# A change to a kernel

A Trainium2 kernel in Tile for eight cores. Each change is traced through the code before it is run; then its result is given, and at the end why.

## The inputs

From the reference program:

~~~python
kernel_name = 'mk_flamingo_gated_d1_seqx_r4_f37d0c'
~~~

The reference program's inputs, by name, type and shape, before any split over the cores:

~~~text
x: bfloat16 [32, 128, 256]
ctx_1024: bfloat16 [32, 128, 256]
g_xattn: bfloat16 [1]
g_ffn: bfloat16 [1]
L0_xattn_w_q: bfloat16 [256, 256]
L0_xattn_b_q: bfloat16 [256]
L0_xattn_w_k: bfloat16 [256, 256]
L0_xattn_b_k: bfloat16 [256]
L0_xattn_w_v: bfloat16 [256, 256]
L0_xattn_b_v: bfloat16 [256]
L0_xattn_w_o: bfloat16 [256, 256]
L0_xattn_b_o: bfloat16 [256]
L0_ffn_W1: bfloat16 [8, 256, 1024]
L0_ffn_b1: bfloat16 [8, 1024]
L0_ffn_W2: bfloat16 [8, 1024, 256]
L0_ffn_b2: bfloat16 [8, 256]
L0_ffn_Wr: bfloat16 [256, 8]
L0_ffn_br: bfloat16 [8]
~~~

## The kernel

This version passes the check below.

~~~python
import concourse.bass as bass
import concourse.tile as tile
from concourse import mybir
from concourse.masks import make_identity
from concourse.libnrt import CoreAddress, get_dma_mask_from_physical, logical_to_physical_core_id
BF = mybir.dt.bfloat16
F32 = mybir.dt.float32
F16 = mybir.dt.float16
I32 = mybir.dt.int32
A = mybir.AluOpType
AF = mybir.ActivationFunctionType
AX = mybir.AxisListType
NEG = -1.0e30
def input_shard_spec():
    s8 = ("core_a", "core_b", "hbm")
    return {"x": (s8, None, None), "ctx_1024": (s8, None, None)}
def gather_to_rank0(tc, cc, out, every, ob):
    nc = tc.nc
    out_v = out.rearrange("(r b) s d -> b s r d", b=4)
    for arm in tc.SwitchCoreId([mybir.EngineType.Pool, mybir.EngineType.SP]):
        r = arm.logical % 8
        first = arm.logical - r
        me = int(arm) % 128
        if r:
            to = logical_to_physical_core_id(first, arm.node_id_4)
            addr = CoreAddress.from_physical(to)
            mask = get_dma_mask_from_physical(me, to)
            for b in range(4):
                cc.remote_dma(every[:, b, r], ob[:, b], remote_sem=cc.sems[b], pid=addr.pnc,
                              routing_id=addr.rid, dma_engine_mask=mask)
        else:
            cc.wait_entry_barrier(synchronizes=[])
            inc = sum(bin(get_dma_mask_from_physical(logical_to_physical_core_id(first + p, arm.node_id_4), me)
                          ).count("1") for p in range(1, 8))
            nc.sync.dma_start(out=out_v[0, :, 0], in_=ob[:, 0])
            for b in range(4):
                cc.wait_inc(cc.sems[b], inc, acquire=[every[:, b]])
                if b:
                    nc.sync.dma_start(out=out_v[b, :, 0], in_=ob[:, b])
                nc.sync.dma_start(out=out_v[b, :, 1:8], in_=every[:, b, 1:8])
def kernel(tc, ins, outs):
    nc = tc.nc
    out = outs[0]
    with (
        tc.tile_pool(name="cst", bufs=1) as cst,
        tc.tile_pool(name="big", bufs=1) as big,
        tc.tile_pool(name="wk", bufs=2) as wk,
    ):
        fr_cm = tc.tile_pool(name="fr", bufs=1)
        fr = fr_cm.__enter__()
        ps_cm = tc.tile_pool(name="ps", bufs=1, space=bass.MemoryType.PSUM)
        ps = ps_cm.__enter__()
        ET = mybir.EngineType
        wn = {k: cst.tile([128, 2, 256], BF, name=f"w{k}n") for k in "qkvo"}
        def load_w(eng, k):
            eng.dma_start(out=wn[k][:], in_=ins[f"L0_xattn_w_{k}"].rearrange("(t p) d -> p t d", p=128))
        load_w(nc.scalar, "k")
        xt = fr.tile([128, 4, 256], BF, name="xt")
        nc.sync.dma_start(out=xt[:], in_=ins["x"].rearrange("b s d -> s b d"))
        g0 = cst.tile([128, 2], BF, name="g0")
        nc.gpsimd.dma_start(out=g0[:, 0:1], in_=ins["g_xattn"][:].unsqueeze(0).to_broadcast([128, 1]))
        nc.gpsimd.dma_start(out=g0[:, 1:2], in_=ins["g_ffn"][:].unsqueeze(0).to_broadcast([128, 1]))
        cx = fr.tile([128, 4, 256], BF, name="cx")
        nc.sync.dma_start(out=cx[:], in_=ins["ctx_1024"].rearrange("b s d -> s b d"))
        mh = cst.tile([128, 4], F32, name="mh")
        nc.vector.memset(mh[:], -0.5)
        warm = cst.tile([128, 4], F32, name="warm")
        nc.scalar.activation(warm[:], mh[:], AF.Tanh)
        load_w(nc.scalar, "q")
        load_w(nc.scalar, "v")
        bqk = cst.tile([4, 2, 4, 16], BF, name="bqk")
        for j, k in enumerate("qk"):
            nc.sync.dma_start(out=bqk[:, j], in_=ins[f"L0_xattn_b_{k}"].rearrange("(m i d) -> m i d", m=4, i=4))
        load_w(nc.sync, "o")
        bor = cst.tile([1, 256], BF, name="bor")
        nc.sync.dma_start(out=bor[:], in_=ins["L0_xattn_b_o"][:].unsqueeze(0))
        bvc = cst.tile([128, 2], BF, name="bvc")
        nc.sync.dma_start(out=bvc[:], in_=ins["L0_xattn_b_v"].rearrange("(t p) -> p t", p=128))
        boc = cst.tile([128, 2], BF, name="boc")
        nc.sync.dma_start(out=boc[:], in_=ins["L0_xattn_b_o"].rearrange("(t p) -> p t", p=128))
        brb = cst.tile([128, 8], BF, name="brb")
        nc.sync.dma_start(out=brb[:], in_=ins["L0_ffn_br"][:].unsqueeze(0).to_broadcast([128, 8]))
        wr = cst.tile([128, 2, 8], BF, name="wr")
        nc.sync.dma_start(out=wr[:], in_=ins["L0_ffn_Wr"].rearrange("(t p) e -> p t e", p=128))
        w1 = [big.tile([128, 2, 1024], BF, name=f"w1_{e}") for e in range(8)]
        w2 = [big.tile([128, 8, 256], BF, name=f"w2_{e}") for e in range(8)]
        b1n = cst.tile([64, 128], BF, name="b1n")
        b2n = cst.tile([8, 256], BF, name="b2n")
        for e in range(8):
            nc.sync.dma_start(out=w1[e][:], in_=ins["L0_ffn_W1"][e].rearrange("(t p) h -> p t h", p=128))
            nc.sync.dma_start(out=w2[e][:], in_=ins["L0_ffn_W2"][e].rearrange("(c p) d -> p c d", p=128))
            if e == 0:
                nc.sync.dma_start(out=b1n[:], in_=ins["L0_ffn_b1"].rearrange("e (c p) -> (e c) p", p=128))
                nc.sync.dma_start(out=b2n[:], in_=ins["L0_ffn_b2"][:])
        kr = {ET.PE: {1: nc.tensor.to_reg(1)}, ET.Activation: {1: nc.scalar.to_reg(1)},
              ET.DVE: {k: nc.vector.to_reg(k) for k in (1, 2, 512)}}
        ident = cst.tile([128, 128], BF, name="ident")
        make_identity(nc, ident[:])
        bpad = cst.tile([4, 2, 4, 32], BF, name="bpad")
        wT = {}
        for k in "kq":
            wT[k] = cst.tile([128, 2, 16, 32], BF, name=f"w{k}T")
            nc.vector.memset(wT[k][:], 0.0)
        nc.vector.memset(bpad[:], 0.0)
        nc.vector.memset(bpad[:, 1, :, 16:17], 1.0)
        wT["v"] = cst.tile([128, 2, 256], BF, name="wvT")
        wT["o"] = cst.tile([128, 2, 256], BF, name="woT")
        NM = [fr.tile([128, 4, 4, 32], BF, name=f"NM{b}") for b in range(4)]
        nc.vector.memset(NM[0][:], 0.0)
        nc.vector.memset(NM[1][:], 0.0)
        ones = cst.tile([128, 128], BF, name="ones")
        crow = cst.tile([128, 256], BF, name="crow")
        row0 = cst.tile([128, 128], BF, name="row0")
        msk = big.tile([128, 5, 8], BF, name="msk")
        mk = cst.tile([128, 128], BF, name="mk")
        mk4 = mk[:].unsqueeze(1).to_broadcast([128, 4, 128])
        mkT = cst.tile([128, 128], BF, name="mkT")
        mkT4 = mkT[:].unsqueeze(1).to_broadcast([128, 4, 128])
        Va = [fr.tile([128, 16, 17], BF, name=f"Va{b}") for b in range(4)]
        io0 = cst.tile([128, 512], F16, name="io0")
        io1 = cst.tile([128, 512], F16, name="io1")
        ut = cst.tile([128, 128], BF, name="ut")
        pid_i = cst.tile([128, 1], F32, name="pid_i")
        AUX = cst.tile([128, 4, 136], BF, name="AUX")
        Ycat = big.tile([128, 2, 1536], BF, name="Ycat")
        RB = big.tile([128, 1536], BF, name="RB")
        xe_t = [big.tile([128, 3, 512], BF, name=f"xe{k}") for k in range(3)]
        ye_t = [big.tile([128, 2, 512], BF, name=f"ye{k}") for k in range(2)]
        tg = cst.tile([128, 2], F32, name="tg")
        cxT = fr.tile([128, 2, 512], BF, name="cxT")
        xnT = fr.tile([128, 2, 512], BF, name="xnT")
        QT = fr.tile([128, 4, 512], BF, name="QT")
        KT = fr.tile([128, 4, 512], BF, name="KT")
        qb = cst.tile([128, 2, 4], F32, name="qb")
        xn = fr.tile([128, 4, 256], BF, name="xn")
        x2 = big.tile([128, 4, 256], F32, name="x2")
        x2n = big.tile([128, 4, 256], BF, name="x2n")
        lg = big.tile([128, 4, 8], F32, name="lg")
        mx = big.tile([128, 4, 8], F32, name="mx")
        nws = cst.tile([128, 8], F32, name="nws")
        M = cst.tile([128, 2, 8], BF, name="M")
        wrg = cst.tile([128, 2, 8], BF, name="wrg")
        lgx = cst.tile([128, 4, 8], F32, name="lgx")
        mv1 = cst.tile([128, 4, 2], F32, name="mv1")
        rs1 = cst.tile([128, 4], F32, name="rs1")
        PTs = [fr.tile([128, 4, 4, 128], BF, name=f"PT{b}") for b in range(4)]
        def pool_constants():
            nc.gpsimd.memset(mk[:], 0.0)
            nc.gpsimd.affine_select(out=mk[:], in_=mk[:], compare_op=A.is_ge, fill=NEG, base=0,
                                    pattern=[[-1, 128]], channel_multiplier=1)
            for b in range(4):
                nc.gpsimd.memset(Va[b][:, :, 16:17], 1.0)
            nc.gpsimd.memset(ones[:], 1.0)
            nc.gpsimd.memset(crow[:], 0.0)
            nc.gpsimd.memset(row0[:], 0.0)
            nc.gpsimd.memset(row0[0:1], 1.0)
            nc.gpsimd.memset(mkT[:], 0.0)
            nc.gpsimd.affine_select(out=mkT[:], in_=mkT[:], compare_op=A.is_ge, fill=NEG, base=0,
                                    pattern=[[1, 128]], channel_multiplier=-1)
            nc.gpsimd.memset(NM[2][:], 0.0)
            nc.gpsimd.memset(NM[3][:], 0.0)
            nc.gpsimd.memset(msk[:, 4], 0.0)
            nc.gpsimd.iota(io0[:], pattern=[[1, 512]], base=0, channel_multiplier=0,
                           allow_small_or_imprecise_dtypes=True)
            nc.gpsimd.iota(io1[:], pattern=[[1, 512]], base=1, channel_multiplier=0,
                           allow_small_or_imprecise_dtypes=True)
            nc.gpsimd.affine_select(out=ut[:], in_=ones[:], compare_op=A.is_gt, fill=0.0, base=0,
                                    pattern=[[1, 128]], channel_multiplier=-1)
            nc.gpsimd.iota(pid_i[:], pattern=[[0, 1]], base=0, channel_multiplier=1,
                           allow_small_or_imprecise_dtypes=True)
            nc.gpsimd.memset(AUX[:], 0.0)
            nc.gpsimd.tensor_copy(AUX[:, :, 32:40], pid_i[:].unsqueeze(1).to_broadcast([128, 4, 8]))
            for j in range(4):
                nc.gpsimd.memset(AUX[:, j, 64:72], float(j))
            for t_ in xe_t:
                nc.gpsimd.memset(t_[:, 2], 0.0)
            for t_ in ye_t:
                nc.gpsimd.memset(t_[:], 0.0)
        def psum(shape, dt, nm, tag):
            return ps.tile(shape, dt, name=nm, tag=tag, bufs={"s": 4, "t": 2, "mm": 2}[tag])
        def rstd(rs, var, n):
            nc.vector.tensor_scalar(rs, var, 1e-5, None, A.add)
            nc.gpsimd.tensor_tensor(rs, rs, mh[:, 0:n], A.pow)
        def ln1_stats(h):
            st1 = wk.tile([128, 2, 6], F32, name="st1", tag="st1")
            j0 = 2 * h
            for j in range(2):
                nc.vector.bn_stats(st1[:, j], xt[:, j0 + j])
            for j in range(2):
                nc.vector.bn_aggr(mv1[:, j0 + j], st1[:, j])
            rstd(rs1[:, j0:j0 + 2], mv1[:, j0:j0 + 2, 1], 2)
        def ln1_apply(h):
            for j in (2 * h, 2 * h + 1):
                nc.vector.tensor_scalar(xn[:, j], xt[:, j], mv1[:, j, 0:1], rs1[:, j:j + 1], A.subtract, A.mult)
        def transpose_pair(src_ap, tag="mm"):
            pt = psum([128, 2, 2, 128], BF, "pt", tag)
            for dt in range(2):
                for j in range(2):
                    nc.tensor.transpose(pt[:, dt, j], src_ap[:, j, dt * 128:(dt + 1) * 128], ident[:])
            return pt
        def halves(dst, h):
            return dst[:, :, 256 * h:256 * h + 256].rearrange("p t (j c) -> p t j c", j=2)
        def heads_evict(k, pt):
            nc.scalar.copy(wT[k][:, :, :, 0:16], pt[:].rearrange("p t j (h d) -> p t (j h) d", d=16))
        def project(k, m, src, tag):
            p = psum([128, 512], F32, "p" + k, tag)
            for t in range(2):
                nc.tensor.matmul(p[:], wT[k][:, t, 4 * m:4 * m + 4], src[:, t], start=t == 0, stop=t == 1)
            return p
        sb, tb, pos_, pxs, st = {}, {}, {}, {}, {}
        def S(b, g):
            tok = slice(128 * b, 128 * b + 128)
            t_ = sb[b, g] = [psum([128, 4, 128], F32, "s", "s") for _ in range(2)]
            for ii in range(2):
                nc.tensor.matmul(t_[ii][:], ident[:], mk4, start=True, stop=False)
            for m in range(4):
                for ii in range(2):
                    r = slice(64 * g + 32 * ii, 64 * g + 32 * ii + 32)
                    nc.tensor.matmul(t_[ii][:, m], QT[r, m, tok], KT[r, m, tok], start=False, stop=m == 3)
        def R(b, i):
            nc.vector.tensor_reduce(NM[b][:, :, i, 16:17], sb[b, i // 2][i % 2][:], axis=AX.X, op=A.max,
                                    negate=True)
        def N(b):
            pn = sb[b, "n"] = psum([128, 4, 128], BF, "pn", "mm")
            for m in range(4):
                nc.tensor.transpose(pn[:, m], NM[b][:, m].rearrange("p i d -> p (i d)"), ident[:])
        def Q(b):
            q2 = sb[b, "q"] = wk.tile([128, 4, 128], BF, name="Q2")
            nc.vector.tensor_tensor(q2[:], sb[b, "n"][:], QT[:, :, 128 * b:128 * b + 128], A.add)
        def T0(b, g, tag):
            t_ = tb[b, g] = [psum([128, 4, 128], F32, "sT", tag) for _ in range(2)]
            for ii in range(2):
                nc.tensor.matmul(t_[ii][:], ident[:], mkT4, start=True, stop=False)
        def T(b, g):
            tok = slice(128 * b, 128 * b + 128)
            pre = (b, g) in tb
            t_ = tb[b, g] if pre else [psum([128, 4, 128], F32, "sT", "t") for _ in range(2)]
            tb[b, g] = t_
            for m in range(4):
                for ii in range(2):
                    r = slice(64 * g + 32 * ii, 64 * g + 32 * ii + 32)
                    nc.tensor.matmul(t_[ii][:, m], KT[r, m, tok], sb[b, "q"][r, m], start=not pre,
                                     stop=m == 3 if pre else True)
        def E(b, g):
            for ii in range(2):
                P = PTs[b][:, 2 * g + ii]
                nc.scalar.activation(P, tb[b, g][ii][:], AF.Exp)
                if b < 3:
                    nc.gpsimd.affine_select(out=P, in_=P, compare_op=A.is_ge, fill=0.0, base=0,
                                            pattern=[[0, 4], [1, 128]], channel_multiplier=-1)
        def V(b):
            po = pos_[b] = psum([128, 16, 17], F32, "po", "mm")
            for i in range(4):
                for m in range(4):
                    nc.tensor.matmul(po[:, 4 * m + i], PTs[b][:, i, m], Va[b][:, 4 * m + i], start=True, stop=True)
        def O(b):
            po = pos_[b]
            ri = wk.tile([128, 16], F32, name="ri")
            nc.vector.reciprocal(ri[:], po[:, :, 16])
            o = st[b, "O"] = wk.tile([128, 16, 16], BF, name="O")
            nc.vector.tensor_tensor(o[:], po[:, :, 0:16], ri[:].unsqueeze(2).to_broadcast([128, 16, 16]), A.mult)
        def P(b):
            o = st[b, "O"]
            pt = psum([128, 2, 128], BF, "ptO", "mm")
            for t in range(2):
                nc.tensor.transpose(pt[:, t], o[:, 8 * t:8 * t + 8].rearrange("p h d -> p (h d)"), ident[:])
            OT = st[b, "OT"] = wk.tile([128, 2, 128], BF, name="OT")
            nc.scalar.copy(OT[:], pt[:])
        def X0(b, tag):
            px = st[b, "px"] = psum([128, 256], F32, "px", tag)
            nc.tensor.matmul(px[:], ident[:], xt[:, b], start=True, stop=False)
            nc.tensor.matmul(px[:], row0[:], crow[:], start=False, stop=False)
        def X(b):
            OT, px = st[b, "OT"], st[b, "px"]
            for t in range(2):
                nc.tensor.matmul(px[:], OT[:, t], wT["o"][:, t], start=False, stop=t == 1)
            pl = st[b, "pl"] = psum([128, 8], F32, "pl", "mm")
            for t in range(2):
                nc.tensor.matmul(pl[:], OT[:, t], M[:, t], start=t == 0, stop=t == 1)
        def B(b):
            px = st[b, "px"]
            st2 = wk.tile([128, 6], F32, name="st2")
            mv2 = st[b, "mv"] = wk.tile([128, 2], F32, name="mv2")
            nc.vector.bn_stats(st2[:], px[:])
            nc.vector.bn_aggr(mv2[:], st2[:])
            rs2 = st[b, "rs"] = wk.tile([128, 1], F32, name="rs2")
            rstd(rs2[:], mv2[:, 1:2], 1)
            nc.vector.scalar_tensor_tensor(lg[:, b], nws[:], mv2[:, 0:1], lgx[:, b], A.mult, A.add)
            nc.vector.tensor_tensor(lg[:, b], lg[:, b], st[b, "pl"][:], A.add)
        def D(b):
            px, mv2, rs2 = st[b, "px"], st[b, "mv"], st[b, "rs"]
            nc.vector.scalar_tensor_tensor(lg[:, b], lg[:, b], rs2[:, 0:1], brb[:], A.mult, A.add)
            nc.vector.max(mx[:, b], lg[:, b])
            nc.vector.tensor_scalar(msk[:, b], lg[:, b], mx[:, b, 1:2], None, A.is_ge)
            nmr = wk.tile([128, 1], F32, name="nmr")
            nc.vector.scalar_tensor_tensor(nmr[:], mv2[:, 0:1], -1.0, rs2[:], A.mult, A.mult)
            nc.scalar.activation(x2n[:, b], px[:], AF.Identity, bias=nmr[:, 0:1], scale=rs2[:, 0:1])
            nc.scalar.copy(x2[:, b], px[:])
        def router_constants():
            pm = psum([128, 8, 8], F32, "pm", "mm")
            for t in range(2):
                for c in range(2):
                    nc.tensor.matmul(pm[:, t], wn["o"][:, c, 128 * t:128 * t + 128], wr[:, c], start=c == 0,
                                     stop=c == 1)
            for c in range(2):
                nc.tensor.matmul(pm[:, 2], ones[:], wr[:, c], start=c == 0, stop=c == 1)
            for b in range(4):
                for c in range(2):
                    nc.tensor.matmul(pm[:, 3 + b], xnT[:, c, 128 * b:128 * b + 128], wr[:, c], start=c == 0,
                                     stop=c == 1)
            nc.scalar.mul(M[:], pm[:, 0:2], tg[:, 0:1])
            nc.scalar.mul(wrg[:], wr[:], tg[:, 0:1])
            nc.vector.tensor_scalar(nws[:], pm[:, 2], -1.0, None, A.mult)
            sd1 = wk.tile([128, 4], F32, name="sd1")
            nc.vector.reciprocal(sd1[:], rs1[:])
            t1 = wk.tile([128, 4, 8], F32, name="t1")
            nc.vector.tensor_tensor(lgx[:], pm[:, 3:7], sd1[:].unsqueeze(2).to_broadcast([128, 4, 8]), A.mult)
            nc.vector.tensor_tensor(t1[:], nws[:].unsqueeze(1).to_broadcast([128, 4, 8]),
                                    mv1[:, :, 0:1].to_broadcast([128, 4, 8]), A.mult)
            nc.vector.tensor_tensor(lgx[:], lgx[:], t1[:], A.subtract)
        def router_constants2():
            pw_ = psum([128, 8], F32, "pw_", "mm")
            for t in range(2):
                nc.tensor.matmul(pw_[:], bvc[:, t:t + 1].to_broadcast([128, 128]), M[:, t], start=t == 0, stop=False)
            for c in range(2):
                nc.tensor.matmul(pw_[:], boc[:, c:c + 1].to_broadcast([128, 128]), wrg[:, c], start=False,
                                 stop=c == 1)
            nc.vector.tensor_tensor(lgx[:], lgx[:], pw_[:].unsqueeze(1).to_broadcast([128, 4, 8]), A.add)
        with tc.manual_schedule(engines={ET.PE, ET.Activation, ET.DVE}):
            for _ in range(6):
                pw0 = psum([128, 512], F32, "pw0", "t")
                nc.tensor.matmul(pw0[:], wT["k"][:, 0, 0:4], wT["k"][:, 0], start=True, stop=True)
            ln1_stats(0)
            ln1_stats(1)
            heads_evict("k", transpose_pair(wn["k"][:]))
            pool_constants()
            pc = [transpose_pair(cx[:, 2 * h:2 * h + 2]) for h in range(2)]
            nc.scalar.copy(halves(cxT[:], 0), pc[0][:])
            nc.vector.tensor_copy(halves(cxT[:], 1), pc[1][:])
            heads_evict("q", transpose_pair(wn["q"][:], "t"))
            nc.vector.tensor_copy(bpad[:, :, :, 0:16], bqk[:])
            pb0 = psum([128, 2, 4], BF, "pb0", "t")
            for j in range(2):
                nc.tensor.transpose(pb0[:, j], bpad[:, j].rearrange("p i d -> p (i d)"), ident[0:4, 0:4])
            ln1_apply(0)
            nc.vector.tensor_scalar(qb[:, 0], pb0[:, 0], 0.25, None, A.mult)
            nc.vector.tensor_copy(qb[:, 1], pb0[:, 1])
            ln1_apply(1)
            def k_evict(m, p, vec=False):
                if vec:
                    nc.vector.tensor_scalar(KT[:, m], p[:], qb[:, 1, m:m + 1], None, A.add)
                else:
                    nc.scalar.activation(KT[:, m], p[:], AF.Identity, bias=qb[:, 1, m:m + 1])
            def q_evict(m, p, vec):
                if vec:
                    nc.vector.tensor_scalar(QT[:, m], p[:], 0.25, qb[:, 0, m:m + 1], A.mult, A.add)
                else:
                    nc.scalar.activation(QT[:, m], p[:], AF.Identity, bias=qb[:, 0, m:m + 1], scale=0.25)
            k_evict(0, project("k", 0, cxT, "s"))
            pxn = [transpose_pair(xn[:, 0:2])]
            nc.vector.tensor_copy(halves(xnT[:], 0), pxn[0][:])
            k_evict(1, project("k", 1, cxT, "s"))
            pxn.append(transpose_pair(xn[:, 2:4]))
            nc.vector.tensor_copy(halves(xnT[:], 1), pxn[1][:])
            pwv = transpose_pair(wn["v"][:])
            nc.vector.tensor_copy(halves(wT["v"][:], 0), pwv[:])
            k_evict(2, project("k", 2, cxT, "s"))
            k_evict(3, project("k", 3, cxT, "s"), vec=True)
            for m in range(4):
                q_evict(m, project("q", m, xnT, "s" if m < 2 else "t"), m % 2 == 1)
            S(0, 0)
            S(0, 1)
            R(0, 0)
            R(0, 1)
            for b in range(4):
                pv = psum([128, 256], F32, "pv", "t")
                for t in range(2):
                    nc.tensor.matmul(pv[:], cxT[:, t, 128 * b:128 * b + 128], wT["v"][:, t], start=t == 0,
                                     stop=t == 1)
                nc.scalar.copy(Va[b][:, :, 0:16], pv[:].rearrange("p (h d) -> p h d", d=16))
            S(1, 0)
            R(0, 2)
            R(0, 3)
            nc.scalar.activation(tg[:], g0[:], AF.Tanh)
            N(0)
            S(1, 1)
            R(1, 0)
            Q(0)
            R(1, 1)
            T(0, 0)
            E(0, 0)
            S(2, 0)
            R(1, 2)
            R(1, 3)
            pwo = transpose_pair(wn["o"][:])
            nc.scalar.mul(halves(wT["o"][:], 0), pwo[:], tg[:, 0:1])
            T(0, 1)
            E(0, 1)
            N(1)
            S(2, 1)
            R(2, 0)
            Q(1)
            R(2, 1)
            T(1, 0)
            E(1, 0)
            pc0 = psum([1, 256], F32, "pc0", "mm")
            for t in range(2):
                nc.tensor.matmul(pc0[:], bvc[:, t:t + 1], wT["o"][:, t], start=t == 0, stop=t == 1)
            nc.vector.scalar_tensor_tensor(crow[0:1], bor[:], tg[0:1, 0:1], pc0[:], A.mult, A.add)
            S(3, 0)
            R(2, 2)
            T(1, 1)
            E(1, 1)
            R(2, 3)
            V(0)
            O(0)
            N(2)
            S(3, 1)
            R(3, 0)
            Q(2)
            P(0)
            T(2, 0)
            E(2, 0)
            R(3, 1)
            router_constants()
            V(1)
            X0(0, "s")
            X(0)
            R(3, 2)
            O(1)
            T(2, 1)
            E(2, 1)
            R(3, 3)
            P(1)
            X0(1, "s")
            router_constants2()
            N(3)
            T0(3, 0, "s")
            B(0)
            Q(3)
            T(3, 0)
            E(3, 0)
            X(1)
            T0(3, 1, "t")
            T(3, 1)
            E(3, 1)
            V(2)
            B(1)
            O(2)
            D(0)
            P(2)
            X0(2, "s")
            X0(3, "s")
            X(2)
            V(3)
            D(1)
            B(2)
            O(3)
            P(3)
            X(3)
            D(2)
            B(3)
            D(3)
        pp = ps.tile([128, 5, 8], F32, name="pp", tag="t", bufs=2)
        nc.tensor.matmul(pp[:], ones[:], msk[:, 4:5].to_broadcast([128, 5, 8]), start=True, stop=False)
        for i in range(4):
            nc.tensor.matmul(pp[:, i + 1:5], ones[:], msk[:, i:i + 1].to_broadcast([128, 4 - i, 8]),
                             start=False, stop=False, skip_group_check=True)
        nc.tensor.matmul(pp[:], ut[:], msk[:], start=False, stop=True)
        ci = big.tile([1, 2, 8], I32, name="ci")
        nc.vector.tensor_scalar(ci[:, 0], pp[0:1, 4], 1.0, None, A.max)
        pos1 = big.tile([128, 4, 8], F32, name="pos1")
        nc.vector.scalar_tensor_tensor(pos1[:], pp[:, 0:4], 1.0, msk[:, 0:4], A.add, A.mult)
        G0 = wk.tile([128, 4, 512], BF, name="G", tag="G", bufs=2)
        for j in range(4):
            nc.vector.tensor_scalar(G0[:, j], io1[:], pos1[:, j, 0:1], None, A.is_equal)
        cb = big.tile([1, 2, 8], F32, name="cb")
        nc.vector.tensor_copy(cb[:, 0], pp[0:1, 4])
        cum = big.tile([1, 8], F32, name="cum")
        nc.vector.tensor_tensor_scan(cum[:], ones[0:1, 0:8], cb[:, 0], 0.0, A.mult, A.add)
        nc.vector.tensor_tensor(cb[:, 1], cum[:], cb[:, 0], A.subtract)
        nc.vector.tensor_scalar(ci[:, 1], cb[:, 1], 1024.0, None, A.min)
        why = "counts and bases come from 0/1 masks over 512 tokens"
        _, cnts = nc.values_load_multi_w_load_instructions(
            ci[:, 0], engines=[ET.PE, ET.Activation, ET.DVE], min_val=1, max_val=512,
            skip_runtime_bounds_check_because=why)
        _, bases = nc.values_load_multi_w_load_instructions(
            ci[:, 1], engines=[ET.DVE], min_val=0, max_val=1024, skip_runtime_bounds_check_because=why)
        ew = big.tile([128, 4, 8], F32, name="ew")
        nc.vector.tensor_tensor(ew[:], lg[:], mx[:, :, 0:1].to_broadcast([128, 4, 8]), A.subtract)
        nc.scalar.activation(ew[:], ew[:], AF.Exp)
        nc.vector.tensor_tensor(ew[:], ew[:], msk[:, 0:4], A.mult)
        sm = big.tile([128, 4], F32, name="sm")
        nc.vector.tensor_reduce(sm[:], ew[:], axis=AX.X, op=A.add)
        nc.vector.reciprocal(sm[:], sm[:])
        nc.vector.tensor_scalar(sm[:], sm[:], tg[:, 1:2], None, A.mult)
        nc.vector.tensor_tensor(AUX[:, :, 0:8], ew[:], sm[:].unsqueeze(2).to_broadcast([128, 4, 8]), A.mult)
        pb1 = ps.tile([128, 64], BF, name="pb1", tag="mm", bufs=2)
        nc.tensor.transpose(pb1[:], b1n[:], ident[0:64, 0:64])
        b1T = cst.tile([128, 64], F32, name="b1T")
        nc.scalar.copy(b1T[:], pb1[:])
        ps_cm.__exit__(None, None, None)
        fr_cm.__exit__(None, None, None)
        bk_cm = tc.tile_pool(name="bk", bufs=1, reuse_waits="tile")
        bk = bk_cm.__enter__()
        ps2_cm = tc.tile_pool(name="ps2", bufs=1, space=bass.MemoryType.PSUM, reuse_waits="tile")
        ps = ps2_cm.__enter__()
        shp = {}
        def set_shapes(e):
            pr, ar, vr = nc.tensor.shape_register(e), nc.scalar.shape_register(e), nc.vector.shape_register(e)
            v2 = nc.vector.shape_register(8 + e)
            one = (kr[ET.DVE][1], kr[ET.DVE][1])
            n1, s5 = (kr[ET.DVE][1], cnts[e]), kr[ET.DVE][512]
            nc.vector.move_shape([vr, v2], [[n1, one, one, one], [n1, (s5, kr[ET.DVE][2]), one, one]])
            for eng, reg, et in ((nc.tensor, pr, ET.PE), (nc.scalar, ar, ET.Activation)):
                k1 = kr[et][1]
                eng.move_shape([reg], [[(k1, cnts[e]), (k1, k1), (k1, k1), (k1, k1)]])
            shp[e] = (pr, ar, vr, v2)
        hTs = {}
        def gather(e):
            set_shapes(e)
            pr, ar, vr, v2 = shp[e]
            G = wk.tile([128, 4, 512], BF, name="G", tag="G", bufs=2) if e else G0
            for j in range(4 if e else 0):
                nc.vector.tensor_scalar(G[:, j].shape_from_register(vr), io1[:].shape_from_register(vr),
                                        pos1[:, j, e:e + 1], None, A.is_equal)
            pg = ps.tile([128, 3, 512], F32, name="pg", tag="pg", bufs=1)
            for k in range(3):
                for j in range(4):
                    lhs = x2n[:, j, 128 * k:128 * k + 128] if k < 2 else AUX[:, j, e:e + 128]
                    nc.tensor.matmul(pg[:, k].shape_from_register(pr), lhs, G[:, j].shape_from_register(pr),
                                     start=j == 0, stop=j == 3)
            xe = xe_t[e % 3]
            nc.vector.tensor_copy(xe[:, 0:2].shape_from_register(v2), pg[:, 0:2].shape_from_register(v2))
            nc.vector.tensor_copy(xe[:, 2].shape_from_register(vr), pg[:, 2].shape_from_register(vr))
            nc.vector.tensor_copy(RB[:, bass.ds(bases[e], 512)], xe[:, 2])
        pys = {}
        def ffn1_chunk(e, c):
            pr, ar, vr, v2 = shp[e]
            xe = xe_t[e % 3]
            if c == 0:
                hTs[e] = wk.tile([128, 8, 512], BF, name="hT", tag="hT", bufs=2)
            ph = ps.tile([128, 512], F32, name="ph", tag="ph", bufs=3)
            for t in range(2):
                nc.tensor.matmul(ph[:].shape_from_register(pr), w1[e][:, t, 128 * c:128 * c + 128],
                                 xe[:, t].shape_from_register(pr), start=t == 0, stop=t == 1)
            nc.scalar.activation(hTs[e][:, c].shape_from_register(ar), ph[:].shape_from_register(ar),
                                 AF.Gelu, bias=b1T[:, 8 * e + c:8 * e + c + 1])
        def ffn2_chunk(e, c):
            pr, ar, vr, v2 = shp[e]
            if c == 0:
                pys[e] = ps.tile([128, 2, 512], F32, name="py", tag="py", bufs=1)
            for t in range(2):
                nc.tensor.matmul(pys[e][:, t].shape_from_register(pr), w2[e][:, c, 128 * t:128 * t + 128],
                                 hTs[e][:, c].shape_from_register(pr), start=c == 0, stop=c == 7)
            if c == 7:
                ye = ye_t[e % 2]
                nc.vector.tensor_copy(ye[:].shape_from_register(v2), pys[e][:].shape_from_register(v2))
                nc.vector.tensor_copy(Ycat[:, :, bass.ds(bases[e], 512)], ye[:])
        def slot_tables():
            pr_ = ps.tile([128, 8, 128], BF, name="pr_", tag="pg", bufs=1)
            for k in range(8):
                nc.tensor.transpose(pr_[:, k], RB[:, 128 * k:128 * k + 128], ident[:])
            nc.vector.tensor_copy(sc[:], pr_[:].rearrange("p k (a c) -> p k a c", c=32)[:, :, 0:3, 0])
            nc.vector.scalar_tensor_tensor(tid[:], sc[:, :, 2], 128.0, sc[:, :, 1], A.mult, A.add)
            for k in range(8):
                nc.vector.tensor_scalar(GT[:, k], io0[:], tid[:, k:k + 1], None, A.is_equal)
        def b2_term(b):
            pw = ps.tile([8, 128], BF, name="pw", tag="ph", bufs=3)
            nc.tensor.transpose(pw[:], AUX[:, b, 0:8], ident[:])
            wT8 = wk.tile([8, 128], BF, name="wT8")
            nc.vector.tensor_copy(wT8[:], pw[:])
            pb = ps.tile([128, 256], F32, name="pb", tag="ph", bufs=3)
            nc.tensor.matmul(pb[:], wT8[:], b2n[:], start=True, stop=True)
            nc.vector.tensor_tensor(x2[:, b], pb[:], x2[:, b], A.add)
        sc = big.tile([128, 8, 3], F32, name="sc")
        tid = big.tile([128, 8], F32, name="tid")
        GT = bk.tile([128, 8, 512], BF, name="GT")
        gather(0)
        gather(1)
        for c in range(8):
            ffn1_chunk(0, c)
        for e in range(8):
            if e + 2 < 8:
                gather(e + 2)
            if e == 6:
                slot_tables()
            for c in range(8):
                if e + 1 < 8:
                    ffn1_chunk(e + 1, c)
                if 2 <= e < 6 and c == 4:
                    b2_term(e - 2)
                ffn2_chunk(e, c)
        Yn = bk.tile([128, 8, 256], BF, name="Yn")
        for k in range(8):
            pt = ps.tile([128, 256], BF, name="ptY", tag="ph", bufs=3)
            for t in range(2):
                nc.tensor.transpose(pt[:, 128 * t:128 * t + 128], Ycat[:, t, 128 * k:128 * k + 128], ident[:])
            if k % 2:
                nc.scalar.mul(Yn[:, k], pt[:], sc[:, k, 0:1])
            else:
                nc.vector.tensor_scalar(Yn[:, k], pt[:], sc[:, k, 0:1], None, A.mult)
        ob = bk.tile([128, 4, 256], BF, name="ob")
        every = bk.tile([128, 4, 8, 256], BF, name="every")
        with tc.collective(replica_groups=[list(range(8))], shared_outs=[every[:]], sems=4) as cc:
            for b in range(4):
                pc = ps.tile([128, 256], F32, name="pc", tag="ph", bufs=3)
                for k in range(8):
                    nc.tensor.matmul(pc[:], GT[:, k, 128 * b:128 * b + 128], Yn[:, k], start=k == 0, stop=k == 7)
                nc.vector.tensor_tensor(ob[:, b], pc[:], x2[:, b], A.add)
            gather_to_rank0(tc, cc, out, every, ob)
        ps2_cm.__exit__(None, None, None)
        bk_cm.__exit__(None, None, None)
~~~

## The check

Each version is built for the chip and then run in the instruction-level simulator with its race detector on. The run must end, and the outputs must be finite and agree with the reference within bounds. A version can fail by a data race, a semaphore race, a deadlock, NaN or inf, wrong values, a read of memory that it has not written, or a refusal by the build. The simulator fills memory that was never written with NaN and refuses most reads of bytes that still belong to an earlier tile. Tile gives a tile its slot at its first write; tiles of one tag take their slots in the order in which the code first writes them, while other ready work may be reordered; a deadlock over slots is found when the kernel is built.

## Change 1, to the kernel above

~~~diff
--- before.py
+++ after.py
@@ -141,6 +141,8 @@
         M = cst.tile([128, 2, 8], BF, name="M")
         wrg = cst.tile([128, 2, 8], BF, name="wrg")
         lgx = cst.tile([128, 4, 8], F32, name="lgx")
+        pms = cst.tile([128, 5, 8], F32, name="pms")
+        pws = cst.tile([128, 8], F32, name="pws")
         mv1 = cst.tile([128, 4, 2], F32, name="mv1")
         rs1 = cst.tile([128, 4], F32, name="rs1")
         PTs = [fr.tile([128, 4, 4, 128], BF, name=f"PT{b}") for b in range(4)]
@@ -245,7 +247,7 @@
             for ii in range(2):
                 P = PTs[b][:, 2 * g + ii]
                 nc.scalar.activation(P, tb[b, g][ii][:], AF.Exp)
-                if b < 3:
+                if (b, g) != (3, 1):
                     nc.gpsimd.affine_select(out=P, in_=P, compare_op=A.is_ge, fill=0.0, base=0,
                                             pattern=[[0, 4], [1, 128]], channel_multiplier=-1)
         def V(b):
@@ -266,14 +268,17 @@
                 nc.tensor.transpose(pt[:, t], o[:, 8 * t:8 * t + 8].rearrange("p h d -> p (h d)"), ident[:])
             OT = st[b, "OT"] = wk.tile([128, 2, 128], BF, name="OT")
             nc.scalar.copy(OT[:], pt[:])
-        def X0(b, tag):
-            px = st[b, "px"] = psum([128, 256], F32, "px", tag)
-            nc.tensor.matmul(px[:], ident[:], xt[:, b], start=True, stop=False)
-            nc.tensor.matmul(px[:], row0[:], crow[:], start=False, stop=False)
+        def X0(h):
+            px = psum([128, 2, 256], F32, "px", "s")
+            nc.tensor.matmul(px[:], ident[:], xt[:, 2 * h:2 * h + 2], start=True, stop=False)
+            nc.tensor.matmul(px[:], row0[:], crow[:].unsqueeze(1).to_broadcast([128, 2, 256]), start=False,
+                             stop=True)
+            for j in range(2):
+                st[2 * h + j, "px"] = px[:, j]
         def X(b):
             OT, px = st[b, "OT"], st[b, "px"]
             for t in range(2):
-                nc.tensor.matmul(px[:], OT[:, t], wT["o"][:, t], start=False, stop=t == 1)
+                nc.tensor.matmul(px, OT[:, t], wT["o"][:, t], start=False, stop=t == 1, skip_group_check=True)
             pl = st[b, "pl"] = psum([128, 8], F32, "pl", "mm")
             for t in range(2):
                 nc.tensor.matmul(pl[:], OT[:, t], M[:, t], start=t == 0, stop=t == 1)
@@ -281,7 +286,7 @@
             px = st[b, "px"]
             st2 = wk.tile([128, 6], F32, name="st2")
             mv2 = st[b, "mv"] = wk.tile([128, 2], F32, name="mv2")
-            nc.vector.bn_stats(st2[:], px[:])
+            nc.vector.bn_stats(st2[:], px)
             nc.vector.bn_aggr(mv2[:], st2[:])
             rs2 = st[b, "rs"] = wk.tile([128, 1], F32, name="rs2")
             rstd(rs2[:], mv2[:, 1:2], 1)
@@ -294,8 +299,8 @@
             nc.vector.tensor_scalar(msk[:, b], lg[:, b], mx[:, b, 1:2], None, A.is_ge)
             nmr = wk.tile([128, 1], F32, name="nmr")
             nc.vector.scalar_tensor_tensor(nmr[:], mv2[:, 0:1], -1.0, rs2[:], A.mult, A.mult)
-            nc.scalar.activation(x2n[:, b], px[:], AF.Identity, bias=nmr[:, 0:1], scale=rs2[:, 0:1])
-            nc.scalar.copy(x2[:, b], px[:])
+            nc.scalar.activation(x2n[:, b], px, AF.Identity, bias=nmr[:, 0:1], scale=rs2[:, 0:1])
+            nc.scalar.copy(x2[:, b], px)
         def router_constants():
             pm = psum([128, 8, 8], F32, "pm", "mm")
             for t in range(2):
@@ -309,23 +314,25 @@
                     nc.tensor.matmul(pm[:, 3 + b], xnT[:, c, 128 * b:128 * b + 128], wr[:, c], start=c == 0,
                                      stop=c == 1)
             nc.scalar.mul(M[:], pm[:, 0:2], tg[:, 0:1])
+            nc.scalar.copy(pms[:], pm[:, 2:7])
             nc.scalar.mul(wrg[:], wr[:], tg[:, 0:1])
-            nc.vector.tensor_scalar(nws[:], pm[:, 2], -1.0, None, A.mult)
-            sd1 = wk.tile([128, 4], F32, name="sd1")
-            nc.vector.reciprocal(sd1[:], rs1[:])
-            t1 = wk.tile([128, 4, 8], F32, name="t1")
-            nc.vector.tensor_tensor(lgx[:], pm[:, 3:7], sd1[:].unsqueeze(2).to_broadcast([128, 4, 8]), A.mult)
-            nc.vector.tensor_tensor(t1[:], nws[:].unsqueeze(1).to_broadcast([128, 4, 8]),
-                                    mv1[:, :, 0:1].to_broadcast([128, 4, 8]), A.mult)
-            nc.vector.tensor_tensor(lgx[:], lgx[:], t1[:], A.subtract)
-        def router_constants2():
             pw_ = psum([128, 8], F32, "pw_", "mm")
             for t in range(2):
                 nc.tensor.matmul(pw_[:], bvc[:, t:t + 1].to_broadcast([128, 128]), M[:, t], start=t == 0, stop=False)
             for c in range(2):
                 nc.tensor.matmul(pw_[:], boc[:, c:c + 1].to_broadcast([128, 128]), wrg[:, c], start=False,
                                  stop=c == 1)
-            nc.vector.tensor_tensor(lgx[:], lgx[:], pw_[:].unsqueeze(1).to_broadcast([128, 4, 8]), A.add)
+            nc.scalar.copy(pws[:], pw_[:])
+        def router_constants2():
+            nc.vector.tensor_scalar(nws[:], pms[:, 0], -1.0, None, A.mult)
+            sd1 = wk.tile([128, 4], F32, name="sd1")
+            nc.vector.reciprocal(sd1[:], rs1[:])
+            t1 = wk.tile([128, 4, 8], F32, name="t1")
+            nc.vector.tensor_tensor(lgx[:], pms[:, 1:5], sd1[:].unsqueeze(2).to_broadcast([128, 4, 8]), A.mult)
+            nc.vector.tensor_tensor(t1[:], nws[:].unsqueeze(1).to_broadcast([128, 4, 8]),
+                                    mv1[:, :, 0:1].to_broadcast([128, 4, 8]), A.mult)
+            nc.vector.tensor_tensor(t1[:], pws[:].unsqueeze(1).to_broadcast([128, 4, 8]), t1[:], A.subtract)
+            nc.vector.tensor_tensor(lgx[:], lgx[:], t1[:], A.add)
         with tc.manual_schedule(engines={ET.PE, ET.Activation, ET.DVE}):
             for _ in range(6):
                 pw0 = psum([128, 512], F32, "pw0", "t")
@@ -368,19 +375,23 @@
             k_evict(3, project("k", 3, cxT, "s"), vec=True)
             for m in range(4):
                 q_evict(m, project("q", m, xnT, "s" if m < 2 else "t"), m % 2 == 1)
+            def VV(b, tag):
+                pv = psum([128, 256], F32, "pv", tag)
+                for t in range(2):
+                    nc.tensor.matmul(pv[:], cxT[:, t, 128 * b:128 * b + 128], wT["v"][:, t], start=t == 0,
+                                     stop=t == 1)
+                nc.scalar.copy(Va[b][:, :, 0:16], pv[:].rearrange("p (h d) -> p h d", d=16))
             S(0, 0)
             S(0, 1)
             R(0, 0)
             R(0, 1)
-            for b in range(4):
-                pv = psum([128, 256], F32, "pv", "t")
-                for t in range(2):
-                    nc.tensor.matmul(pv[:], cxT[:, t, 128 * b:128 * b + 128], wT["v"][:, t], start=t == 0,
-                                     stop=t == 1)
-                nc.scalar.copy(Va[b][:, :, 0:16], pv[:].rearrange("p (h d) -> p h d", d=16))
+            VV(0, "t")
+            VV(1, "t")
             S(1, 0)
             R(0, 2)
             R(0, 3)
+            VV(2, "mm")
+            VV(3, "mm")
             nc.scalar.activation(tg[:], g0[:], AF.Tanh)
             N(0)
             S(1, 1)
@@ -393,9 +404,9 @@
             R(1, 2)
             R(1, 3)
             pwo = transpose_pair(wn["o"][:])
-            nc.scalar.mul(halves(wT["o"][:], 0), pwo[:], tg[:, 0:1])
             T(0, 1)
             E(0, 1)
+            nc.scalar.mul(halves(wT["o"][:], 0), pwo[:], tg[:, 0:1])
             N(1)
             S(2, 1)
             R(2, 0)
@@ -403,63 +414,60 @@
             R(2, 1)
             T(1, 0)
             E(1, 0)
-            pc0 = psum([1, 256], F32, "pc0", "mm")
-            for t in range(2):
-                nc.tensor.matmul(pc0[:], bvc[:, t:t + 1], wT["o"][:, t], start=t == 0, stop=t == 1)
-            nc.vector.scalar_tensor_tensor(crow[0:1], bor[:], tg[0:1, 0:1], pc0[:], A.mult, A.add)
             S(3, 0)
             R(2, 2)
+            R(2, 3)
+            pc0 = psum([1, 256], F32, "pc0", "mm")
+            for t in range(2):
+                nc.tensor.matmul(pc0[:], bvc[:, t:t + 1], wT["o"][:, t], start=t == 0, stop=t == 1)
             T(1, 1)
             E(1, 1)
-            R(2, 3)
             V(0)
-            O(0)
+            nc.vector.scalar_tensor_tensor(crow[0:1], bor[:], tg[0:1, 0:1], pc0[:], A.mult, A.add)
             N(2)
             S(3, 1)
             R(3, 0)
             Q(2)
-            P(0)
+            O(0)
+            R(3, 1)
             T(2, 0)
             E(2, 0)
-            R(3, 1)
+            P(0)
+            X0(0)
             router_constants()
             V(1)
-            X0(0, "s")
-            X(0)
             R(3, 2)
-            O(1)
             T(2, 1)
             E(2, 1)
             R(3, 3)
+            O(1)
+            X(0)
             P(1)
-            X0(1, "s")
-            router_constants2()
             N(3)
-            T0(3, 0, "s")
-            B(0)
+            X0(1)
+            T0(3, 1, "s")
             Q(3)
             T(3, 0)
             E(3, 0)
-            X(1)
-            T0(3, 1, "t")
             T(3, 1)
             E(3, 1)
+            router_constants2()
+            B(0)
+            X(1)
             V(2)
+            O(2)
             B(1)
-            O(2)
+            P(2)
             D(0)
-            P(2)
-            X0(2, "s")
-            X0(3, "s")
+            V(3)
+            O(3)
+            D(1)
+            P(3)
             X(2)
-            V(3)
-            D(1)
+            X(3)
             B(2)
-            O(3)
-            P(3)
-            X(3)
+            B(3)
             D(2)
-            B(3)
             D(3)
         pp = ps.tile([128, 5, 8], F32, name="pp", tag="t", bufs=2)
         nc.tensor.matmul(pp[:], ones[:], msk[:, 4:5].to_broadcast([128, 5, 8]), start=True, stop=False)
~~~

### Trace

1. The diff, hunk by hunk.
 - Two `cst` F32 tiles: `pms` [128,5,8] and `pws` [128,8].
 - `E`: the Pool `affine_select` is now skipped only for (3,1).
 - `X0(h)`: one `px` [128,2,256] F32 (2 KiB, one bank) on tag "s" for two batches. `st[b,"px"]` becomes an AP.
 - `X`, `B`, `D`: `px[:]` becomes `px`; `X` gains `skip_group_check=True`.
 - `router_constants`: ScalarE copies `pm[:, 2:7]` to `pms` and `pw_` to `pws`. The VectorE part moves to `router_constants2`.
 - `VV(b, tag)`: two value projections stay on "t", two go to "mm".
 - The scale of `wT["o"]` moves behind `E(0,1)`; `pc0`, `R(2,3)` and the `crow` write move.
 - The tail is reordered; `T0(3,0)` is gone and `T0(3,1)` moves to "s".

2. `E` and masks. Is every tile masked exactly once? `T(3,0)` finds no `tb[3,0]`, so `pre` is False, it uses `start=True` on "t", and `E(3,0)` now runs `affine_select`. `T0(3,1,"s")` writes `mkT4` with start, `T(3,1)` has `pre` True and accumulates, and `E(3,1)` skips the select. Both keep f − p ≥ 0. Each tile is masked once; the four P slices of batch 3 are written before `V(3)`, and the select is issued before it in the code, so Tile orders it.

3. `px` values. `ident` × `xt[:, 2h:2h+2]` is 512 columns with `start=True`, so the bank's bits are cleared and every column is written. `row0` × `crow` broadcast to [128,2,256] adds to all of them. `X(0)` then adds to columns 0–255 and `X(1)` to 256–511, both with `start=False`. No further start hits this bank while `px` lives, so the bits stay set; the Trainium skill (PSUM) says a matmul without the first flag adds where the bit is set. Sums are right. The group was stopped in `X0`, and the later partial-region adds carry `skip_group_check=True`, the argument that `pp` already uses for partial-region adds.

4. The shared bank now has several engines. PE `X(1)` writes half 1 while DVE `B(0)` reads half 0: a conflict? `B(0)` comes before `X(1)` in the code and both touch one tile; Tile serializes same-bank accesses of two engines, so `X(1)` waits for `bn_stats` of `B(0)`. Could that wait close a cycle? DVE before `B(0)`: `O(1)`, `Q(3)`, `router_constants2`. These need `V(1)`, `N(3)`, `pms`, `pws`, all earlier on PE and ScalarE than `X(1)`. No cycle. The ScalarE reads of `D(0)` follow `B(1)` in the code and are ordered behind it likewise. `X(2)`, `X(3)` both precede `B(2)`.

5. Tag "s", four slots. `S(3,0)` takes two after `R(2,0)`, `R(2,1)`; `S(3,1)` two after `R(2,2)`, `R(2,3)`, both now ahead of it on DVE. `X0(0)` needs one of `R(3,0)`, `R(3,1)`, whose DVE predecessors `Q(2)`, `O(0)` need only `N(2)`, `V(0)`, earlier on PE. `X0(1)` and `T0(3,1)` need the other three, all behind `R(3,3)`. Live at the end: `px`, `px`, two `sT`, which is four. Nothing later asks for "s".

6. Tag "t", two slots: `VV(0)`, `VV(1)`, then `T(0,0)` through `T(3,0)` in pairs, then `pp`. Each pair needs the preceding `E`, which ScalarE issues before the next one. `T(0,0)` needs two copies that ScalarE issues earlier. Closed.

7. Tag "mm", two slots, first part. `VV(2)`, `VV(3)` follow `pxn[1]` and `pwv`, both read by DVE earlier. `N(0)` and `pwo` follow the two copies. `N(1)` takes what `Q(0)` released. `pc0` takes the slot of `pwo` after the scale on ScalarE, now behind `E(0,1)` but ahead of `E(1,0)`, or the one that `Q(1)` frees. `V(0)` takes the other. `N(2)` needs `pc0` read by the `crow` write, whose DVE predecessors are `R(2,2)`, `R(2,3)`; these need `S(2,1)`, already issued. Good.

8. "mm", second part. `P(0)` follows `O(0)`; `pm` follows `Q(2)`; `pw_` takes the slot of `ptO` after the `OT` copy; `V(1)` takes that of `pm` after `pms`. Then `pl` of `X(0)`, `ptO` of `P(1)`, `N(3)`. Live: `pl` 0 until `B(0)`, which DVE runs after `Q(3)`, which needs `N(3)`. Does `N(3)` get the slot of `pl` 0? Under strict rotation it would (`pw_` 0, `V(1)` 1, `pl` 0, `ptO` 1, `N(3)` 0), a deadlock.

9. That rotation has to be tested against the starting kernel. There the sequence is `pm`, `V(1)`, `pl` 0, `ptO`, `pw_`; rotation would give `pw_` the slot of `pl` 0, freed by `B(0)`, while the read of `pw_` precedes `B(0)` on DVE. That version builds, so slots come from a free pool at the first write. Here `N(3)` takes the slot of `ptO`, freed by the `OT` copy, whose ScalarE predecessors are `pws` and `E(2,1)`. Neither waits on `N(3)`. The suspicion of step 8 falls.

10. "mm", tail. `X(1)` takes the slot of `N(3)` after `Q(3)`; `V(2)` that of `pl` 0 after `B(0)`; `P(2)` that of `V(2)` or of `pl` 1; `V(3)`, `P(3)` after `B(1)`, the `OT` copy and `O(3)`. `X(2)`, `X(3)` put both `pl` in the two slots, with `V(3)` read by `O(3)` and `ptO` copied. `B(2)`, `B(3)` free them before `pb1`.

11. `wk` tiles, two slots each. `mv2`, `rs2`: `B(2)` follows `D(0)` and `D(1)` on DVE; the ScalarE reads of `rs2` need `X(0)`, `X(1)` only. `OT`: `P(2)` after `X(0)`, `P(3)` after `X(1)`; `X(2)`, `X(3)` use the two live ones. `O`: `O(2)` after `P(0)`, `O(3)` after `P(1)`. No third live tile.

12. Router arithmetic. `pms[:, 0]` is `pm[:, 2]` and `pms[:, 1:5]` is `pm[:, 3:7]`. `t1` becomes `pws` − `t1` and is added, equal to the old subtract then add. `nws` and `lgx` are written in `router_constants2`, before `B(0)`. `wrg` and `M` precede the `pw_` matmuls. `crow[0:1]` precedes `X0(0)`, and `wT["o"]` precedes `pc0`.

13. Legality. The copies are ScalarE from PSUM to SBUF F32; the broadcast moving operand has the form of `mk4`; 512 F32 columns fit one bank. Growth is 192 data bytes per partition.

14. Weighing: no data, order or slot fault is found. The riskiest access is the `N(3)` allocation beside the live `pl` of `X(0)`; `nc.scalar.copy(OT[:], pt[:])` of `P(1)` frees the other slot. The half-bank sharing of `px` closes through code order. The forecast is a pass.

Verdict before the run: it passes the check (chance of passing: 88 in 100).

### Result

The version passed the check.

## Why change 1 passed

A near version read memory that it had not written, or went out of bounds:

~~~text
concourse.bass_interp.WorkerFailure: Worker process crashed during simulation: 1 (exit code 1), 2 (exit code 1), 3 (exit code 1), 4 (exit code 1), 5 (exit code 1), 6 (exit code 1), 7 (exit code 1), 8 (exit code 1)
Worker 1 raised RuntimeError: Attempt to read data for sbuf tensor M_241 (id: 83) accessed memory that's uninitialized
(The other workers' errors are in this exception's `raised`, and on stderr.)
~~~

From that version to this one:

~~~diff
--- before.py
+++ after.py
@@ -273,5 +273,5 @@
             nc.tensor.matmul(px[:], ident[:], xt[:, 2 * h:2 * h + 2], start=True, stop=False)
             nc.tensor.matmul(px[:], row0[:], crow[:].unsqueeze(1).to_broadcast([128, 2, 256]), start=False,
-                             stop=False)
+                             stop=True)
             for j in range(2):
                 st[2 * h + j, "px"] = px[:, j]
@@ -279,5 +279,5 @@
             OT, px = st[b, "OT"], st[b, "px"]
             for t in range(2):
-                nc.tensor.matmul(px, OT[:, t], wT["o"][:, t], start=False, stop=t == 1)
+                nc.tensor.matmul(px, OT[:, t], wT["o"][:, t], start=False, stop=t == 1, skip_group_check=True)
             pl = st[b, "pl"] = psum([128, 8], F32, "pl", "mm")
             for t in range(2):
@@ -435,4 +435,5 @@
             P(0)
             X0(0)
+            router_constants()
             V(1)
             R(3, 2)
@@ -447,5 +448,4 @@
             T0(3, 1, "s")
             Q(3)
-            router_constants()
             T(3, 0)
             E(3, 0)
~~~

The near version broke at the order of `M`. `X(0)` reads it in `nc.tensor.matmul(pl[:], OT[:, t], M[:, t], ...)`, and its only writer is `nc.scalar.mul(M[:], pm[:, 0:2], tg[:, 0:1])` inside `router_constants`. The reordered list calls `router_constants()` directly after `X0(0)`; `V(1)`, `T(2,1)`, `O(1)` and then `X(0)` follow, so Tile sees the write before the read and makes the read wait for it.

In the near version the call stood after `Q(3)`, behind `X(0)`. At `X(0)` no instruction had written `M`, so nothing existed to wait for, and the message names exactly that tile: a read of uninitialized `M_241`. Moving the call is the difference that answers it. The rule comes from the code's order and the message.

The near version also differs in `stop=True` and `skip_group_check=True` on `px`. Its message says nothing about those, so their effect alone is not run. In the passing version the shared `px` bank stays right because only the `ident` matmul has `start=True`, covering all 512 columns. The later adds find the bits set, as the Trainium skill's PSUM page describes, and Tile orders PE writes and VectorE reads of the one tile.

On a chip. No chip run of this version is shown, and a pass in the simulator leaves that open.

The trace in hindsight. The forecast was right. Step 11 is too narrow where it says that the ScalarE reads of `rs2` need `X(0)`, `X(1)` only: the activation in `D` also reads `nmr`, which VectorE writes in the same `D`. For `D(0)` and `D(1)` that write stands ahead of `B(2)`, so the step's conclusion holds. Step 12 came nearest to the deciding order, but closed only "`wrg` and `M` precede the `pw_` matmuls"; the read of `M` in `X(0)` was not listed, though step 8 places `pw_` before `pl` of `X(0)`, which implies it. The trace instead called the `N(3)` slot the riskiest access; the near version failed elsewhere.

Recounted and holding: four "s" tiles at the end (two `px`, two `sT`), 160 + 32 = 192 bytes of growth, and the argument in step 9 that strict rotation would have blocked the starting kernel. The pass settles the slot doubts of steps 5 to 10 for the build and the shared-bank doubt of steps 3 and 4 for the simulator.

To carry over. When a change reorders calls in a manually scheduled list, name for each moved call every tile it reads and confirm that the call writing that tile stands earlier, here `router_constants()` before `X(0)` for `M`, before turning to slots.
